# A change to a kernel

A Trainium2 kernel in Tile for eight cores. Each change is traced through the code before it is run; then its result is given, and at the end why.

## The inputs

From the reference program:

~~~python
kernel_name = 'mk_early_fusion_d1_tok_img768_r4_2d7279'
~~~

The reference program's inputs, by name, type and shape, before any split over the cores:

~~~text
x: bfloat16 [32, 3, 224, 224]
txt: bfloat16 [32, 77, 192]
L0_tok_W: bfloat16 [192, 768]
L0_tok_b: bfloat16 [192]
L0_ffn_fc1_w: bfloat16 [768, 192]
L0_ffn_fc1_b: bfloat16 [768]
L0_ffn_fc2_w: bfloat16 [192, 768]
L0_ffn_fc2_b: bfloat16 [192]
L0_ffn_gate_pair: bfloat16 [6, 2, 192]
L0_ffn_atom_in_w: bfloat16 [5, 768, 192]
L0_ffn_atom_in_b: bfloat16 [5, 768]
L0_ffn_atom_out_w: bfloat16 [5, 192, 768]
L0_ffn_atom_out_b: bfloat16 [5, 192]
L0_ffn_balance_bias: bfloat16 [6, 2]
~~~

## The kernel

This version passes the check below. Parts that the changes do not touch are left out, as marked.

~~~python
from concourse import mybir, bass
from concourse.libnrt import PhysicalAddress, get_dma_mask_from_physical, logical_to_physical_core_id
BF = mybir.dt.bfloat16
F32 = mybir.dt.float32
ALU = mybir.AluOpType
AF = mybir.ActivationFunctionType
AX = mybir.AxisListType
EPS = 1e-5
RN = 192.0 ** -0.5
NEG = -30000.0
SC = 1.0 / (192.0 ** 0.5)
ORDER = """
tok00:P0 tok01:P0 hs00:A0 tok10:P0 hs01:A0 st00:G2 st01:V0 pw00:G0 tok11:P0 hs10:A0 t2st:V0 pw01:G0 n00:V0 t2pw:G0
gh0:S0 n01:V0 gh1:S0 st10:G2 T00:P0 hs11:A0 gh3:S0 Te00:V0 T01:P0 cg0:A0 gy0:S0 st11:V0 wfc10:P0 pw10:G0 gy1:S0 Te01:A1
wfc11:P0 gh2:S0 n10:V0 pw11:G0 S1:P0 wfc1e1:A0 t2n:V0 cg0p:G0 gy3:S0 T10:P0 wfc1e0:A0 n11:V0 S0:P0 gy2:S0 mx1:V0 Te10:A1
ldw:S0 T11:P0 t2T:P0 wfc21:P0 Te11:A1 cTe:G0 t2Te:V0 mx0:V0 E1:A0 S2:P0 wfc2e1:V1 E0:A0 PT1:P0 S3:P0 mx2:V0 PTe1:A0
PT0:P0 mx3:V0 E2:A0 P1:P0 wfc20:P0 pr1:V0 PTe0:A0 cS:P0 E3:A0 PT2:P0 P0:P0 PTe2:V1 s21:A0 hb1:G0 cmx:V0 P2:P0 pr0:V0
PT3:P0 wfc2e0:A0 t2S:P0 sm1:G2 pr2:V0 waout:P0 cE:A0 s20:A0 cPT:P0 pq1:G0 cPTe:V0 t2mx:V0 PTe3:A0 cP:P0 wain:P0 s22:A0
sm0:G2 n21:V0 waoute:A0 cpr:V0 Y1:P0 pq0:G0 cs2:A0 Ye1:V1 t2E:A0 csm:V0 sm2:G2 f111:P0 tbl:A0 n20:V0 t2PT:P0 f110:P0
cpw2:G0 waine:V1 Y0:P0 P3:P0 chb:G0 Ye0:A0 cn2:V0 f112:P0 pq2:G0 cd:V0 csq:A0 f100:P0 cyx:G0 ge11:A0 t2PTe:V1 cg1:G0
f102:P0 n22:V0 ge12:A0 f101:P0 ge10:A0 pr3:V0 Y2:P0 ge00:A0 f21:P0 Ye2:V1 s23:A0 hb0:G0 ctanh:A0 ge01:A0 cg2:V0 ge02:A0
hb2:G0 cG:P0 f120:P0 ob1:A1 cGe:V0 sm3:V0 f122:P0 bc:G0 hb3:G0 ge20:A0 f121:P0 ge22:A0 f20:P0 pq3:G0 ge21:A0 send1:G0
n23:V0 t2P:P0 ob0:A1 Y3:P0 t2pr:V0 f22:P0 send0:G0 Ye3:A0 t2hb:G0 f130:P0 ob2:A1 t2pq:G0 ex:P0 ge30:A0 send2:G0 t2n2:V0
f132:P0 exg:A0 ws:V0 t2Y:P0 ge32:A0 ex2:P0 t2Ye:V0 f131:P0 exp:V0 f1t:P0 ge31:A0 get:A0 f23:P0 sendp:G0 f2t:P0 ob3:V0
send3:G0 obt:V0 sendt:G0 fin:P0 fo:V0
"""
ROWS = ("core_a", "core_b", "hbm")
def input_shard_spec():
    return {
        "x": (ROWS, None, None, None),
        "txt": (ROWS, None, None),
        "L0_ffn_atom_in_w": (None, ROWS, None),
        "L0_ffn_atom_in_b": (None, ROWS),
        "L0_ffn_atom_out_w": (None, None, ROWS),
    }
def kernel(tc, ins, outs):
    nc = tc.nc
# ... lines 38 to 43 left out
    land2 = nc.dram_tensor("land_t", [8, 68, 192], BF)
    GROUPS = [list(range(8))]
    with (
        tc.sbuf_pool(name="sb", bufs=1) as sb,
        tc.sbuf_pool(name="wk", bufs=3) as wk,
        tc.psum_pool(name="ps", bufs=8) as pp,
    ):
        def psum(shape, dtype=F32):
            return pp.tile(shape, dtype, name="pst", tag="ps")
        V, A, G, T = nc.vector, nc.scalar, nc.gpsimd, nc.tensor
        lands = [sb.tile([128, 8, 2, 192], BF, name=f"land{b}") for b in range(4)]
        PE, ACT, DVE, POOL, SP = mybir.EngineType.PE, mybir.EngineType.Activation, mybir.EngineType.DVE, mybir.EngineType.Pool, mybir.EngineType.SP
        ones = sb.tile([128, 128], BF, name="ones")
        V.memset(ones[:], 1.0)
        ident = sb.tile([128, 128], BF, name="ident")
        V.memset(ident[:], 0.0)
        pl = sb.tile([128, 8, 2, 192], BF, name="pl")
        wsb = sb.tile([96, 2, 2048], BF, name="wsb")
        txtb = sb.tile([125, 2, 192], BF, name="txtb")
        xs = sb.tile([112, 2, 4096], BF, name="xs")
        h_t2 = sb.tile([128, 192], BF, name="h_t2")
        gt = sb.tile([24, 2, 192], BF, name="gt")
        bb = sb.tile([24, 2], BF, name="bb")
        ain_s = sb.tile([96, 992], BF, name="ain_s")
        aout_s = sb.tile([96, 992], BF, name="aout_s")
        ainT = sb.tile([97, 992], BF, name="ainT")
        aoutT = sb.tile([97, 5, 192], BF, name="aoutT")
        fc1s = sb.tile([128, 1184], BF, name="fc1s")
        fc2s = sb.tile([96, 2, 768], BF, name="fc2s")
        fc1T = sb.tile([97, 2, 768], BF, name="fc1T")
        fc2T = sb.tile([128, 6, 192], BF, name="fc2T")
        b2bc = sb.tile([128, 192], BF, name="b2bc")
# ... lines 76 to 78 left out
        def load_x(b, h0, h1, eng=nc.sync):
            q, h = b // 2, b % 2
            for c in range(3):
                eng.dma_start(
                    out=xs[64 * h + 16 * c:64 * h + 16 * c + 16, q, 224 * h0:224 * h1].rearrange("p (h w) -> p h w", w=224),
                    in_=x[b, c].rearrange("(h p) w -> p h w", p=16)[:, h0:h1, :])
        for h in range(2):
            nc.gpsimd.dma_start(out=txtb[64 * h + 60:64 * h + 61], in_=tokb[None, None, :].to_broadcast([1, 2, 192]))
        G.affine_select(out=ident[:], in_=ident[:], pattern=[[-1, 128]], compare_op=ALU.not_equal, fill=1.0, base=0, channel_multiplier=1)
        for h in range(2):
            nc.gpsimd.dma_start(out=txtb[64 * h:64 * h + 60], in_=txt[h:4:2, 0:60, :].rearrange("b t d -> t b d"))
        for h0, h1 in ((0, 10), (10, 14)):
            load_x(0, h0, h1, nc.sync)
            load_x(1, h0, h1, nc.scalar)
        load_x(2, 0, 10, nc.sync)
        load_x(3, 0, 10, nc.gpsimd)
        load_x(2, 10, 14, nc.sync)
        nc.sync.dma_start(out=h_t2[:], in_=txt[:, 45:77, :])
        nc.sync.dma_start(out=gt[:], in_=gate[None].to_broadcast([4, 6, 2, 192]))
        nc.sync.dma_start(out=bb[:], in_=balb[None].to_broadcast([4, 6, 2]))
        nc.sync.dma_start(out=fc1s[:, 0:1152], in_=fc1w.rearrange("(p i) d -> p (i d)", i=6))
        nc.sync.dma_start(out=fc2s[:], in_=fc2w.rearrange("(k p) h -> p k h", p=96))
        nc.sync.dma_start(out=fc1T[96:97, 1, :].rearrange("o (i p) -> o i p", i=6), in_=fc1b[None].rearrange("o (p i) -> o i p", i=6))
        nc.sync.dma_start(out=b2bc[:], in_=fc2b[None].to_broadcast([128, 192]))
        V.memset(pl[:, 0:7].bitcast(F32), 0.0)
        V.memset(wsb[:].rearrange("p k (a f) -> p k a f", a=2)[:, :, :, 768:1024].bitcast(F32), 0.0)
        for k in range(2):
            V.tensor_copy(wsb[:, k, 1024:1792], wsb[:, k, 0:768])
        e0 = sb.tile([128, 128], BF, name="e0")
        V.memset(e0[:], 0.0)
        for h in range(2):
            G.affine_select(out=e0[:], in_=e0[:], pattern=[[0, 128]], compare_op=ALU.not_equal, fill=1.0, base=-60 - 64 * h, channel_multiplier=1)
        zero = sb.tile([128, 128], BF, name="zero")
        V.memset(zero[:], 0.0)
        mR = sb.tile([128, 128], BF, name="mR")
        G.affine_select(out=mR[:], in_=zero[:], pattern=[[-1, 128]], compare_op=ALU.is_ge, fill=NEG, base=0, channel_multiplier=1)
        def sub_mask(name, P, blk, nb, lo=0):
            t = sb.tile([P, P], BF, name=name)
            G.affine_select(out=t[:].rearrange("p (b n) -> p b n", b=nb), in_=mR[0:P, 0:P].rearrange("p (b n) -> p b n", b=nb),
                            pattern=[[blk, nb], [0, blk]], compare_op=ALU.is_ge, fill=NEG, base=blk - 1, channel_multiplier=-1)
            if lo:
                G.memset(t[:].rearrange("p (b n) -> p b n", b=nb)[:, :, 0:lo], NEG)
            return t
        mRc = sub_mask("mRc", 24, 6, 4)
        e1 = sb.tile([128, 128], BF, name="e1")
# ... lines 124 to 128 left out
        gsend = sb.tile([128, 4, 24], BF, name="gsend")
        V.memset(gsend[:], 0.0)
        hid = sb.tile([97, 384], BF, name="hid")
        yv = [sb.tile([128, 2, 224], BF, name=f"yv{b}") for b in range(4)]
        yvt = sb.tile([128, 224], BF, name="yvt")
        yvc = sb.tile([24, 194], BF, name="yvc")
# ... lines 135 to 139 left out
        y2s = [sb.tile([128, 2, 224], BF, name=f"y2s{b}") for b in range(4)]
        y2st = sb.tile([128, 224], BF, name="y2st")
        for t in y2s:
            V.memset(t[:, :, 192:224], 0.0)
        V.memset(y2st[:, 192:224], 0.0)
        V.memset(ain_s[:, 960:992], 0.0)
        V.memset(aout_s[:, 960:992], 0.0)
        V.memset(fc1s[:, 1152:1184], 0.0)
        V.memset(ainT[0:96, 960:992], 0.0)
        y2T = [sb.tile([97, 2, 256], BF, name=f"y2T{b}") for b in range(4)]
        y2Tt = sb.tile([97, 2, 68], BF, name="y2Tt")
        perm = [[sb.tile([128, 128], BF, name=f"perm{j}{tt}") for tt in range(2)] for j in range(2)]
        sel = sb.tile([128, 68], BF, name="sel")
        load_x(3, 10, 14, nc.gpsimd)
        G.memset(pl[:, 7].bitcast(F32), 0.0)
        parts = sb.tile([128, 2, 192], BF, name="parts")
        ev = sb.tile([128, 4, 8, 24], BF, name="ev")
        WT = sb.tile([128, 16, 192], BF, name="WT")
        warm_in = sb.tile([128, 2], F32, name="warm_in")
        V.memset(warm_in[:], 0.0)
        nh = sb.tile([128, 2], F32, name="nh")
        V.memset(nh[:], -0.5)
        ph = sb.tile([128, 2], F32, name="ph")
        V.memset(ph[:], 0.5)
        def warm():
            w = psum([128, 512])
            for _ in range(8):
                T.matmul(w[:].rearrange("p (a b) -> p a b", a=4), lhsT=ones[:], rhs=ones[:, None, :].to_broadcast([128, 4, 128]), start=True, stop=True)
            V.memset(parts[:].bitcast(F32), 0.0)
            A.activation(warm_in[:, 1:2], warm_in[:, 0:1], AF.Exp)
        def w_tok():
            for g in range(4):
                pw_ps = psum([128, 4, 192], BF)
                for u in range(4):
                    pw = 4 * g + u
                    for k in range(2):
                        T.transpose(pw_ps[:, u, 96 * k:96 * k + 96], wsb[:, k, pw:pw + 2033:16], ident[0:96, 0:96])
                V.tensor_copy(WT[:, 4 * g:4 * g + 4, :], pw_ps[:])
        def hot(n):
            w = psum([128, 512])
            for _ in range(n):
                T.matmul(w[:].rearrange("p (a b) -> p a b", a=4), lhsT=ones[:], rhs=ones[:, None, :].to_broadcast([128, 4, 128]), start=True, stop=True)
        C, S, ST = {}, {}, {}
        ITEMS = [(it[:-3], it[-2], int(it[-1])) for it in ORDER.split()]
        OPT = {name: o for name, _, o in ITEMS}
        def stage(*names):
            def deco(fn):
                for nm_ in names:
                    ST[nm_[0]] = lambda e, a=nm_[1:]: fn(*a, e)
                return fn
            return deco
        def evict(e, dst, src):
            (A.copy if e == "A" else V.tensor_copy)(dst, src)
        def ln_tiles(key, n):
            S["ln", key] = tuple(sb.tile([128, n], F32, name=f"ln{key}_{u}") for u in range(4))
        junk = sb.tile([128, 192], BF, name="junk")
        def ln_sums(key, j, src, P, dst=None):
            su, q = S["ln", key][0:2]
            if dst is not None:
                A.activation(dst, src, AF.Copy, accum_out=su[:P, j:j + 1])
            A.activation(junk[:P], src, AF.Square, scale=RN, accum_out=q[:P, j:j + 1])
        def ln_mid(key, P, srcs, o):
            su, q, m, t = (a[:P] for a in S["ln", key])
            n = q.shape[1]
            if o == 0:
                st = sb.tile([128, n, 6], F32, name=f"st{key}")
                mv = sb.tile([128, n, 2], F32, name=f"mv{key}")
                for j in range(n):
                    V.bn_stats(st[:P, j], srcs[j])
                for j in range(n):
                    V.bn_aggr(mv[:P, j], st[:P, j])
                V.tensor_scalar(q[:, :, None], mv[:P, :, 1:2], EPS, None, ALU.add)
                S["mean", key] = [mv[:P, j, 0:1] for j in range(n)]
                return
            S["mean", key] = [m[:, j:j + 1] for j in range(n)]
            if o == 1:
                V.tensor_scalar(m, su, 1.0 / 192, None, ALU.mult)
                V.scalar_tensor_tensor(t, su, 1.0 / 192 ** 2, su, ALU.mult, ALU.mult)
                V.tensor_tensor(q, q, t, ALU.subtract)
                V.tensor_scalar(q, q, 0.0, EPS, ALU.max, ALU.add)
            else:
                G.tensor_scalar(m, su, 1.0 / 192, None, ALU.mult)
                G.tensor_tensor(t, m, m, ALU.mult)
                G.tensor_tensor(q, q, t, ALU.subtract)
                G.tensor_scalar(q, q, 0.0, EPS, ALU.max, ALU.add)
        def ln_pow(key, P):
            q = S["ln", key][1][:P]
            G.tensor_tensor(q, q, nh[:P, 0:q.shape[1]], ALU.pow)
        def normalize(dst, src, key, j, P):
            V.tensor_scalar(dst, src, S["mean", key][j], S["ln", key][1][:P, j:j + 1], ALU.subtract, ALU.mult)
        def rowmax_neg(src, dst):
            V.tensor_reduce(dst, src, AX.X, ALU.max, negate=True)
        @stage(("wfc10", 0), ("wfc11", 1))
        def _(k, e):
            p = psum([128, 6, 128], BF)
            for i in range(6):
                o = 192 * i + 96 * k
                T.transpose(p[:, i, :], fc1s[:, o:o + 128], ident[:])
            S["wfc1", k] = p
        @stage(("wfc1e0", 0), ("wfc1e1", 1))
        def _(k, e):
            evict(e, fc1T[0:96, k, :], S["wfc1", k][0:96].rearrange("p i c -> p (i c)"))
        @stage(("wfc20", 0), ("wfc21", 3))
        def _(i0, e):
            p = psum([128, 3, 192], BF)
            for i in range(3):
                for k in range(2):
                    T.transpose(p[:, i, 96 * k:96 * k + 96], fc2s[:, k, i0 + i:768:6], ident[0:96, 0:96])
            S["wfc2", i0] = p
        @stage(("wfc2e0", 0), ("wfc2e1", 3))
        def _(i0, e):
            evict(e, fc2T[:, i0:i0 + 3, :], S["wfc2", i0][:])
        @stage(("wain", ain_s), ("waout", aout_s))
        def _(src, e):
            p = psum([128, 10, 96], BF)
            for a in range(10):
                T.transpose(p[:, a, :], src[:, 96 * a:96 * a + 128], ident[0:96, 0:96])
            S["w", id(src)] = p
        @stage(("waine",))
        def _(e):
            evict(e, ainT[0:96, 0:960].rearrange("p (a d) -> p a d", a=10), S["w", id(ain_s)][0:96])
        @stage(("waoute",))
        def _(e):
            evict(e, aoutT[0:96].rearrange("p a (k d) -> p (a k) d", k=2), S["w", id(aout_s)][0:96])
        yx = sb.tile([24, 2, 98], BF, name="yxc")
        hcs = sb.tile([24, 192], F32, name="hc")
        h2c = sb.tile([24, 192], F32, name="h2c")
        h2cb = sb.tile([24, 192], BF, name="h2cb")
        yf = sb.tile([24, 192], F32, name="yfc")
        rg = sb.tile([24, 2], F32, name="rgc")
        ry = sb.tile([24, 1], F32, name="ryc")
        dt = sb.tile([24, 2], F32, name="dtc")
        dd = sb.tile([24, 6], F32, name="ddc")
        junkc = sb.tile([24, 192], F32, name="junkc")
        ln_tiles("c2", 1)
        @stage(*[(f"gh{b}", b) for b in range(4)])
        def _(b, e):
            nc.sync.dma_start(out=hcs[6 * b:6 * b + 6], in_=hs[b][0:6, 0, :])
        @stage(*[(f"gy{b}", b) for b in range(4)])
        def _(b, e):
            nc.sync.dma_start(out=yvc[6 * b:6 * b + 6, 0:193], in_=yv[b][0:6, 0, 0:193])
        @stage(("csm",))
        def _(e):
            ln_mid("c2", 24, [h2c[:]], OPT["csm"])
        @stage(("cpw2", "c2"))
        def _(key, e):
            ln_pow(key, 24)
        @stage(("cS",))
        def _(e):
            s = C["s"] = psum([24, 24])
            T.matmul(s[:], lhsT=ident[0:24, 0:24], rhs=mRc[:], start=True, stop=False)
            for k in range(2):
                T.matmul(s[:], lhsT=yTc[:, k, :], rhs=yTc[:, k, :], start=False, stop=(k == 1))
        yTc = sb.tile([96, 2, 24], BF, name="yTc")
        @stage(("cTe",))
        def _(e):
            for q in range(2):
                G.tensor_copy(yTc[:].rearrange("p k (q h n) -> p k q h n", q=2, h=2)[:, :, q], yT[q][:, :, :, 0:6])
        nmc = sb.tile([24, 1], F32, name="nmc")
        Pc = sb.tile([24, 24], BF, name="Pc")
        PTc = sb.tile([24, 24], BF, name="PTc")
        rsc = sb.tile([24, 1], F32, name="rsc")
        @stage(("cmx",))
        def _(e):
            rowmax_neg(C["s"][:], nmc[:])
            V.tensor_scalar(nmc[:], nmc[:], SC, None, ALU.mult)
        @stage(("cE",))
        def _(e):
            A.activation(Pc[:], C["s"][:], AF.Exp, bias=nmc[:], scale=SC)
        @stage(("cPT",))
        def _(e):
            C["pt"] = psum([24, 24], BF)
            T.transpose(C["pt"][:], Pc[:], ident[0:24, 0:24])
        @stage(("cPTe",))
        def _(e):
            V.tensor_copy(PTc[:], C["pt"][:])
        @stage(("cP",))
        def _(e):
            C["pv"] = psum([24, 193])
            T.matmul(C["pv"][:], lhsT=PTc[:], rhs=yvc[:, 0:193], start=True, stop=True)
        @stage(("cpr",))
        def _(e):
            pv = C["pv"]
            V.reciprocal(rsc[:], pv[:, 192:193])
            V.scalar_tensor_tensor(h2c[:], pv[:, 0:192], rsc[:], hcs[:], ALU.mult, ALU.add, accum_out=S["ln", "c2"][0][:24, 0:1])
        @stage(("cs2",))
        def _(e):
            if OPT["csm"]:
                ln_sums("c2", 0, h2c[:], 24)
        @stage(("chb",))
        def _(e):
            G.tensor_copy(h2cb[:], h2c[:])
        @stage(("cn2",))
        def _(e):
            normalize(yf[:], h2c[:], "c2", 0, 24)
        @stage(("cyx",))
        def _(e):
            G.tensor_copy(yx[:, :, 0:96], yf[:].rearrange("p (k f) -> p k f", k=2))
        @stage(("csq",))
        def _(e):
            A.activation(junk[:24], yf[:], AF.Square, accum_out=ry[:])
        @stage(("cg0",))
        def _(e):
            for r in range(2):
                A.activation(junk[:24], gt[:, r, :], AF.Square, accum_out=rg[:, r:r + 1])
        @stage(("cg0p",))
        def _(e):
            G.tensor_scalar(rg[:], rg[:], 1e-24, None, ALU.max)
            G.tensor_tensor(rg[:], rg[:], nh[0:24, 0:2], ALU.pow)
        @stage(("cd",))
        def _(e):
            for r in range(2):
                V.scalar_tensor_tensor(junkc[:], yf[:], 1.0, gt[:, r, :], ALU.mult, ALU.mult, accum_out=dt[:, r:r + 1])
        @stage(("cg1",))
        def _(e):
            G.tensor_scalar(ry[:], ry[:], 1e-24, None, ALU.max)
            G.tensor_tensor(ry[:], ry[:], nh[0:24, 0:1], ALU.pow)
            G.tensor_tensor(dt[:], dt[:], rg[:], ALU.mult)
            G.tensor_tensor(dt[:], dt[:], ry[:].to_broadcast([24, 2]), ALU.mult)
            G.tensor_tensor(dt[:], dt[:], bb[:], ALU.add)
            G.tensor_tensor(dd[:, 0:1], dt[:, 0:1], dt[:, 1:2], ALU.subtract)
        @stage(("ctanh",))
        def _(e):
            A.activation(dd[:, 2:3], dd[:, 0:1], AF.Tanh, scale=0.5)
        @stage(("cg2",))
        def _(e):
            V.scalar_tensor_tensor(dd[:, 1:2], dd[:, 2:3], -1.0, dd[:, 2:3], ALU.mult, ALU.max)
            V.tensor_scalar(dd[:, 3:4], dd[:, 1:2], 0.5, 0.5, ALU.mult, ALU.add)
            V.scalar_tensor_tensor(yx[:, 0, 96:97], dd[:, 0:1], 0.0, dd[:, 3:4], ALU.is_ge, ALU.mult)
            V.scalar_tensor_tensor(yx[:, 0, 97:98], dd[:, 0:1], 0.0, dd[:, 3:4], ALU.is_lt, ALU.mult)
        @stage(("cG",))
        def _(e):
            pt2 = C["G"] = psum([98, 4, 24], BF)
            for k in range(2):
                T.transpose(pt2[0:96, 2 + k, :], h2cb[:, 96 * k:96 * k + 96], ident[0:24, 0:24])
            for k in range(2):
                T.transpose(pt2[0:98, k, :], yx[:, k, :], ident[0:24, 0:24])
        @stage(("cGe",))
        def _(e):
            V.tensor_copy(gsend[0:98, 0:2, :], C["G"][0:98, 0:2, :])
            V.tensor_copy(gsend[0:96, 2:4, :], C["G"][0:96, 2:4, :])
        yT = [sb.tile([96, 2, 2, 256], BF, name=f"yTq{q}") for q in range(2)]
        yTt = sb.tile([96, 2, 128], BF, name="yTt")
        hs = [sb.tile([128, 2, 192], F32, name=f"hs{b}") for b in range(4)]
        h2 = [sb.tile([128, 2, 192], F32, name=f"h2_{b}") for b in range(4)]
        h2b = [sb.tile([128, 2, 192], BF, name=f"h2b_{b}") for b in range(4)]
        h2t = sb.tile([128, 192], F32, name="h2t")
        h2bt = sb.tile([128, 192], BF, name="h2bt")
        nms = [sb.tile([128, 2], F32, name=f"nm{b}") for b in range(5)]
        rss = [sb.tile([128, 2, 1], F32, name=f"rs{b}") for b in range(5)]
        Ps = [sb.tile([128, 384], BF, name=f"P{b}") for b in range(5)]
        PTs = [sb.tile([128, 3, 128], BF, name=f"PT{b}") for b in range(5)]
        QJ = [(q, j) for q in range(2) for j in range(2)]
# ... lines 393 to 399 left out
        def _(q, j, e):
            s0 = 2048 * j
            hp = [psum([128, 192]) for _ in range(2)]
            for pw in range(16):
                for h in range(2):
                    T.matmul(hp[h][:], lhsT=xs[64 * h:64 * h + 48, q, s0 + pw:s0 + 2048:16], rhs=WT[64 * h:64 * h + 48, pw, :],
                             start=(pw == 0), stop=False, tile_position=(64 * h, 0))
            for h in range(2):
                T.matmul(hp[h][:], lhsT=(e0, e1)[j][64 * h:64 * h + 61, :], rhs=txtb[64 * h:64 * h + 61, q, :], start=False, stop=True, tile_position=(64 * h, 0))
            S["hp", q, j] = hp
        @stage(*[(f"hs{q}{j}", q, j) for q, j in QJ])
        def _(q, j, e):
            for h in range(2):
                if OPT[f"st{q}{j}"]:
                    ln_sums(f"k{q}{j}", h, S["hp", q, j][h][:], 128, hs[2 * q + h][:, j, :])
                else:
                    A.copy(hs[2 * q + h][:, j, :], S["hp", q, j][h][:])
        @stage(*[(f"st{q}{j}", q, j) for q, j in QJ])
        def _(q, j, e):
            ln_mid(f"k{q}{j}", 128, [t[:] for t in S["hp", q, j]], OPT[f"st{q}{j}"])
        @stage(*[(f"pw{q}{j}", q, j) for q, j in QJ])
        def _(q, j, e):
            ln_pow(f"k{q}{j}", 128)
        @stage(*[(f"n{q}{j}", q, j) for q, j in QJ])
        def _(q, j, e):
            for h in range(2):
                normalize(yv[2 * q + h][:, j, 0:192], hs[2 * q + h][:, j, :], f"k{q}{j}", h, 128)
        @stage(*[(f"T{q}{j}", q, j) for q, j in QJ])
        def _(q, j, e):
            pt = S["T", q, j] = psum([128, 2, 2, 128], BF)
            for h in range(2):
                for k in range(2):
                    T.transpose(pt[:, k, h, :], yv[2 * q + h][:, j, 96 * k:96 * k + 128], ident[:])
        @stage(*[(f"Te{q}{j}", q, j) for q, j in QJ])
        def _(q, j, e):
            evict(e, yT[q][:, :, :, 128 * j:128 * j + 128], S["T", q, j][0:96])
        @stage(*[(f"S{b}", b) for b in range(4)])
        def _(b, e):
            y = yT[b // 2][:, :, b % 2, :]
            s = S["s", b] = psum([128, 384])
            T.matmul(s[:, 0:128], lhsT=ident[:], rhs=mR[:], start=True, stop=False)
            for k in range(2):
                T.matmul(s[:, 0:128], lhsT=y[:, k, 0:128], rhs=y[:, k, 0:128], start=False, stop=(k == 1))
            T.matmul(s[:, 128:384], lhsT=y[:, 0, 128:256], rhs=y[:, 0, :], start=True, stop=False)
            T.matmul(s[:, 256:384], lhsT=ident[:], rhs=mR[:], start=False, stop=False)
            T.matmul(s[:, 128:384], lhsT=y[:, 1, 128:256], rhs=y[:, 1, :], start=False, stop=True)
        @stage(*[(f"mx{b}", b) for b in range(4)])
        def _(b, e):
            s, nm = S["s", b], nms[b]
            rowmax_neg(s[:, 0:128], nm[:, 0:1])
            rowmax_neg(s[:, 128:384], nm[:, 1:2])
            V.tensor_scalar(nm[:], nm[:], SC, None, ALU.mult)
        @stage(*[(f"E{b}", b) for b in range(4)])
        def _(b, e):
            s, nm, P = S["s", b], nms[b], Ps[b]
            A.activation(P[:, 0:128], s[:, 0:128], AF.Exp, bias=nm[:, 0:1], scale=SC)
            A.activation(P[:, 128:384], s[:, 128:384], AF.Exp, bias=nm[:, 1:2], scale=SC)
        @stage(*[(f"PT{b}", b) for b in range(4)], ("t2PT", 4))
        def _(b, e):
            pt = S["pt", b] = psum([128, 3, 128], BF)
            for i in range(3):
                T.transpose(pt[:, i, :], Ps[b][:, 128 * i:128 * i + 128], ident[:])
        @stage(*[(f"PTe{b}", b) for b in range(4)], ("t2PTe", 4))
        def _(b, e):
            evict(e, PTs[b][:], S["pt", b][:])
        @stage(*[(f"P{b}", b) for b in range(4)])
        def _(b, e):
            pv = S["pv", b] = psum([128, 2, 193])
            T.matmul(pv[:, 0, :], lhsT=PTs[b][:, 0, :], rhs=yv[b][:, 0, 0:193], start=True, stop=True)
            for i in range(2):
                T.matmul(pv[:, 1, :], lhsT=PTs[b][:, 1 + i, :], rhs=yv[b][:, i, 0:193], start=(i == 0), stop=(i == 1))
        @stage(*[(f"pr{b}", b) for b in range(4)])
        def _(b, e):
            pv = S["pv", b]
            V.reciprocal(rss[b][:], pv[:, :, 192:193])
            for j in range(2):
                V.scalar_tensor_tensor(h2[b][:, j, :], pv[:, j, 0:192], rss[b][:, j], hs[b][:, j, :], ALU.mult, ALU.add, accum_out=S["ln", f"b{b}"][0][:, j:j + 1])
        @stage(*[(f"s2{b}", b) for b in range(4)])
        def _(b, e):
            if OPT[f"sm{b}"]:
                for j in range(2):
                    ln_sums(f"b{b}", j, h2[b][:, j, :], 128)
        @stage(*[(f"sm{b}", b) for b in range(4)])
        def _(b, e):
            ln_mid(f"b{b}", 128, [h2[b][:, j, :] for j in range(2)], OPT[f"sm{b}"])
        @stage(*[(f"pq{b}", b) for b in range(4)])
        def _(b, e):
            ln_pow(f"b{b}", 128)
        @stage(*[(f"hb{b}", b) for b in range(4)])
        def _(b, e):
            G.tensor_tensor(h2b[b][:], h2[b][:], b2bc[:, None, :].to_broadcast([128, 2, 192]), ALU.add)
        @stage(*[(f"n2{b}", b) for b in range(4)])
        def _(b, e):
            for j in range(2):
                normalize(y2s[b][:, j, 0:192], h2[b][:, j, :], f"b{b}", j, 128)
        @stage(*[(f"Y{b}", b) for b in range(4)])
        def _(b, e):
            pt = S["Y", b] = psum([128, 2, 256], BF)
            for j in range(2):
                for k in range(2):
                    T.transpose(pt[:, k, 128 * j:128 * j + 128], y2s[b][:, j, 96 * k:96 * k + 128], ident[:])
        @stage(*[(f"Ye{b}", b) for b in range(4)])
        def _(b, e):
            evict(e, y2T[b][0:96], S["Y", b][0:96])
        @stage(("t2st",))
        def _(e):
            st = sb.tile([128, 6], F32, name="stt2")
            S["mvt"] = sb.tile([128, 2], F32, name="mvt2")
            V.bn_stats(st[:], h_t2[:])
            V.bn_aggr(S["mvt"][:], st[:])
            V.tensor_scalar(S["ln", "t"][1][:], S["mvt"][:, 1:2], EPS, None, ALU.add)
        @stage(("t2pw",))
        def _(e):
            q = S["ln", "t"][1]
            G.tensor_tensor(q[:], q[:], nh[:, 0:1], ALU.pow)
        @stage(("t2n",))
        def _(e):
            V.tensor_scalar(yvt[:, 0:192], h_t2[:], S["mvt"][:, 0:1], S["ln", "t"][1][:], ALU.subtract, ALU.mult)
        @stage(("t2T",))
        def _(e):
            pt = S["T", "t"] = psum([128, 2, 128], BF)
            for k in range(2):
                T.transpose(pt[:, k, :], yvt[:, 96 * k:96 * k + 128], ident[:])
        @stage(("t2Te",))
        def _(e):
            V.tensor_copy(yTt[:], S["T", "t"][0:96])
        @stage(("t2S",))
        def _(e):
            s = S["s", 4] = psum([128, 384])
            for k in range(2):
                T.matmul(s[:, 256:384], lhsT=yTt[:, k, :], rhs=yTt[:, k, :], start=(k == 0), stop=False)
            T.matmul(s[:, 256:384], lhsT=ident[:], rhs=mR2[:], start=False, stop=True)
            for k in range(2):
                for b in range(4):
                    T.matmul(s[32 * b:32 * b + 32, 0:256], lhsT=yTt[:, k, 32 * b:32 * b + 32], rhs=yT[b // 2][:, k, b % 2, :],
                             start=(k == 0), stop=(k == 1), tile_position=(0, 32 * b))
        @stage(("t2mx",))
        def _(e):
            nm = nms[4]
            rowmax_neg(S["s", 4][:], nm[:, 0:1])
            V.tensor_scalar(nm[:, 0:1], nm[:, 0:1], SC, None, ALU.mult)
        @stage(("t2E",))
        def _(e):
            A.activation(Ps[4][:], S["s", 4][:], AF.Exp, bias=nms[4][:, 0:1], scale=SC)
        @stage(("t2P",))
        def _(e):
            pv = S["pv", 4] = psum([128, 193])
            T.matmul(pv[:], lhsT=PTs[4][:, 2, :], rhs=yvt[:, 0:193], start=True, stop=False)
            for tt in range(2):
                for b in range(4):
                    T.matmul(pv[32 * b:32 * b + 32, :], lhsT=PTs[4][:, tt, 32 * b:32 * b + 32], rhs=yv[b][:, tt, 0:193],
                             start=False, stop=(tt == 1), tile_position=(0, 32 * b))
        @stage(("t2pr",))
        def _(e):
            pv = S["pv", 4]
            st = sb.tile([128, 6], F32, name="stt3")
            S["mvt3"] = sb.tile([128, 2], F32, name="mvt3")
            V.reciprocal(rss[4][:, 0], pv[:, 192:193])
            V.scalar_tensor_tensor(h2t[:], pv[:, 0:192], rss[4][:, 0], h_t2[:], ALU.mult, ALU.add)
            V.bn_stats(st[:], h2t[:])
            V.bn_aggr(S["mvt3"][:], st[:])
            V.tensor_scalar(S["ln", "t2"][1][:], S["mvt3"][:, 1:2], EPS, None, ALU.add)
        @stage(("t2pq",))
        def _(e):
            q = S["ln", "t2"][1]
            G.tensor_tensor(q[:], q[:], nh[:, 0:1], ALU.pow)
        @stage(("t2hb",))
        def _(e):
            G.tensor_tensor(h2bt[:], h2t[:], b2bc[:], ALU.add)
        @stage(("t2n2",))
        def _(e):
            V.tensor_scalar(y2st[:, 0:192], h2t[:], S["mvt3"][:, 0:1], S["ln", "t2"][1][:], ALU.subtract, ALU.mult)
        @stage(("t2Y",))
        def _(e):
            pt = S["Y", "t"] = psum([128, 2, 128], BF)
            for k in range(2):
                T.transpose(pt[:, k, :], y2st[:, 96 * k:96 * k + 128], ident[:])
        @stage(("t2Ye",))
        def _(e):
            for k in range(2):
                evict(e, y2Tt[0:96, k, :].rearrange("p (b n) -> p b n", b=4), S["Y", "t"][0:96, k, :].rearrange("p (b n) -> p b n", b=4)[:, :, 15:32])
        ob = [sb.tile([128, 2, 192], BF, name=f"ob{b}") for b in range(4)]
        ob2 = sb.tile([68, 192], BF, name="obt")
        gm = [sb.tile([128, 6, 256], BF, name=f"gm{b}") for b in range(4)]
        gmt = sb.tile([128, 6, 68], BF, name="gmt")
        def ffn1(key, N, yy, i0, per):
            f = S["f", key] = psum([128, per, N])
            for i in range(per):
                for k in range(2):
                    K = 96 + k
                    T.matmul(f[:, i, :], lhsT=fc1T[0:K, k, 128 * (i0 + i):128 * (i0 + i) + 128], rhs=yy[0:K, k, :], start=(k == 0), stop=(k == 1))
        BI = [(b, i) for b in range(4) for i in range(3)]
        @stage(*[(f"f1{b}{i}", b, i) for b, i in BI])
        def _(b, i, e):
            ffn1((b, i), 256, y2T[b], 2 * i, 2)
        @stage(*[(f"ge{b}{i}", b, i) for b, i in BI])
        def _(b, i, e):
            A.activation(gm[b][:, 2 * i:2 * i + 2, :], S["f", (b, i)][:], AF.Gelu)
        @stage(("f1t",))
        def _(e):
            ffn1("t", 68, y2Tt, 0, 6)
        @stage(("get",))
        def _(e):
            A.activation(gmt[:], S["f", "t"][:], AF.Gelu)
        @stage(("tbl",))
        def _(e):
            A.activation(warm_in[:, 1:2], warm_in[:, 0:1], AF.Gelu)
        @stage(*[(f"f2{b}", b) for b in range(4)])
        def _(b, e):
            o = S["o", b] = psum([128, 2, 192])
            for j in range(2):
                for tt in range(2):
                    T.matmul(o[:, j, :], lhsT=perm[j][tt][:], rhs=h2b[b][:, tt, :], start=(tt == 0), stop=False)
                for i in range(6):
                    T.matmul(o[:, j, :], lhsT=gm[b][:, i, j:j + 255:2], rhs=fc2T[:, i, :], start=False, stop=(i == 5))
        @stage(*[(f"ob{b}", b) for b in range(4)])
        def _(b, e):
            evict(e, ob[b][:], S["o", b][:])
        @stage(("f2t",))
        def _(e):
            o = S["o", "t"] = psum([68, 192])
            T.matmul(o[:], lhsT=sel[:], rhs=h2bt[:], start=True, stop=False)
            for i in range(6):
                T.matmul(o[:], lhsT=gmt[:, i, :], rhs=fc2T[:, i, :], start=False, stop=(i == 5))
        @stage(("obt",))
        def _(e):
            V.tensor_copy(ob2[:], S["o", "t"][:])
        evt = ev[:].rearrange("p k r (b n) -> p k (r b) n", n=6)
        ws = sb.tile([128, 2, 2], F32, name="ws")
        @stage(("ex",))
        def _(e):
            tw = C["tw"] = psum([128, 2, 2])
            for n in range(6):
                p0 = 32 * (n % 4)
                T.matmul(tw[p0:p0 + 32, n // 4, :], lhsT=evt[:, 0, :, n], rhs=ident[:, 96:98], start=True, stop=True, tile_position=(0, p0))
            hp = C["hx"] = psum([128, 384])
            sets = [(0, slice(0, 2), 0), (1, slice(2, 4), 64), (2, slice(4, 6), 128), (3, slice(0, 5, 2), 192), (4, slice(1, 6, 2), 288)]
            for a, sl, o in sets:
                n = 64 if a < 3 else 96
                for k in range(2):
                    K = 96 + k
                    T.matmul(hp[:, o:o + n], lhsT=ainT[0:K, 192 * a + 96 * k:192 * a + 96 * k + 128], rhs=evt[0:K, k, :, sl].rearrange("p i n -> p n i"), start=(k == 0), stop=(k == 1))
        @stage(("ws",))
        def _(e):
            V.tensor_copy(ws[:, 0, :], C["tw"][:, 0, :])
            V.tensor_copy(ws[0:64, 1, :], C["tw"][0:64, 1, :])
        @stage(("exg",))
        def _(e):
            A.activation(hid[0:96], C["hx"][0:96], AF.Gelu)
        @stage(("ex2",))
        def _(e):
            pA = psum([128, 2, 192])
            pB = psum([64, 2, 192])
            for n in range(6):
                left = n // 2
                right = 3 + n % 2
                lcol = left * 64 + (n % 2) * 32
                rcol = 192 + (n % 2) * 96 + (n // 2) * 32
                tgt = pA if n < 4 else pB
                p0 = 32 * (n % 4)
                for r, (col, dst) in enumerate(((lcol, right), (rcol, left))):
                    T.matmul(tgt[p0:p0 + 32, r, :], lhsT=hid[0:97, col:col + 32], rhs=aoutT[0:97, dst, :], start=True, stop=True, tile_position=(0, p0))
            C["pAB"] = ((pA, 128), (pB, 64))
        @stage(("exp",))
        def _(e):
            tmp = [sb.tile([128, 192], F32, name=f"ext{t}") for t in range(2)]
            for t, (pt, P) in enumerate(C["pAB"]):
                V.tensor_scalar(tmp[t][0:P], pt[0:P, 0, :], ws[0:P, t, 0:1], None, ALU.mult)
            for t, (pt, P) in enumerate(C["pAB"]):
                V.scalar_tensor_tensor(parts[0:P, t, :], pt[0:P, 1, :], ws[0:P, t, 1:2], tmp[t][0:P], ALU.mult, ALU.add)
        @stage(("fin",))
        def _(e):
            f = C["fin"] = psum([128, 2, 192])
            ff = f[:].rearrange("p a b -> p (a b)")
            T.matmul(ff, lhsT=ident[:], rhs=parts[:].rearrange("p a b -> p (a b)"), start=True, stop=False)
            for n in range(6):
                p0 = 32 * (n % 4)
                for k in range(2):
                    T.matmul(f[p0:p0 + 32, n // 4, 96 * k:96 * k + 96], lhsT=evt[0:96, 2 + k, :, n], rhs=ident[0:96, 0:96], start=False, stop=False, tile_position=(0, p0))
            for r in range(1, 8):
                T.matmul(ff, lhsT=ident[:], rhs=pl[:, r].rearrange("p a b -> p (a b)"), start=False, stop=(r == 7))
        @stage(("fo",))
        def _(e):
            f = C["fin"]
            fo = sb.tile([128, 2, 192], BF, name="fo")
            V.tensor_copy(fo[:, 0, :], f[:, 0, :])
            V.tensor_copy(fo[0:64, 1, :], f[0:64, 1, :])
            nc.scalar.dma_start(out=out[:, 0:4, :].rearrange("i n d -> n i d"), in_=fo[:, 0, :])
            nc.scalar.dma_start(out=out[:, 4:6, :].rearrange("i n d -> n i d"), in_=fo[0:64, 1, :])
        def consts2():
            for j in range(2):
                for tt in range(2):
                    V.memset(perm[j][tt][:, 64 - 64 * tt:128 - 64 * tt], 0.0)
                    V.tensor_copy(perm[j][tt][:, 64 * tt:64 * tt + 64], ident[:, j:j + 127:2])
            V.tensor_copy(sel[:].rearrange("p (b n) -> p b n", b=4), ident[:].rearrange("p (b n) -> p b n", b=4)[:, :, 15:32])
            V.memset(hid[96:97], 0.125)
            for t in y2T + [y2Tt]:
                V.memset(t[96:97, 1, :], 1.0)
            V.memset(yx[:, 1, 96:97], 1.0)
            V.memset(yx[:, 1, 97:98], 0.0)
            V.memset(ainT[96:97, :], 0.0)
        @stage(("ldw",))
        def _(e):
            nc.sync.dma_start(out=ain_s[:, 0:960].rearrange("p (a d) -> p a d", a=5), in_=ainw.rearrange("a h d -> h a d"))
            nc.sync.dma_start(out=aout_s[:, 0:960].rearrange("p (a d) -> p a d", a=10), in_=aoutw.rearrange("a (k p) h -> p (a k) h", p=96))
            nc.sync.dma_start(out=ainT[96:97, 0:960].rearrange("p (a k d) -> p a k d", a=5, k=2)[:, :, 1, :], in_=ainb[None])
            nc.sync.dma_start(out=aoutT[96:97], in_=aoutb[None])
        with tc.collective(replica_groups=GROUPS, shared_outs=[ev[:], pl[:]] + [l[:] for l in lands] + [land2[:]], sems=8) as cc:
            def to_rank0(sem, pairs, acq, stores, own=()):
                for arm in tc.SwitchCoreId([POOL, SP], n=128):
                    me = arm.logical % 8
                    base = arm.logical - me
                    def ph_(r):
                        return logical_to_physical_core_id(base + r, arm.node_id_4, trn_type="TRN2")
                    tgt = ph_(0)
                    if me:
                        pa = PhysicalAddress.from_phys(tgt, node_id=arm.node_id_4)
                        mask = get_dma_mask_from_physical(arm.pa.phys, tgt)
                        for dst, src in pairs(me):
                            cc.remote_dma(dst, src, remote_sem=sem, pid=pa.pnc, routing_id=pa.rid, dma_engine_mask=mask, local_sem=cc.sems[7])
                    else:
                        for o, i in own:
                            nc.sync.dma_start(out=o, in_=i)
                        cc.wait_entry_barrier(synchronizes=acq)
                        tot = sum(bin(get_dma_mask_from_physical(ph_(r), tgt)).count("1") for r in range(1, 8))
                        cc.wait_inc(sem, tot * len(pairs(1)), acquire=acq)
                        for o, i in stores:
                            nc.sync.dma_start(out=o, in_=i)
            def bcast():
                inc = cc.remote_dma_broadcast_einops(ev[:], gsend[:], remote_sem=cc.sems[0], repeat="R p k f -> S p k R f")
                cc.wait_inc(cc.sems[0], inc, acquire=[ev[:]])
            def send_parts():
                to_rank0(cc.sems[1], lambda me: [(pl[:, me], parts[:])], [pl[:]], [])
            def send(b):
                if b == "t":
                    to_rank0(cc.sems[6], lambda me: [(land2[me], ob2[:])], [land2[:]],
                             [(out[4:32, 256:273, :].rearrange("b t d -> b (t d)"),
                               land2[1:8].rearrange("r (b t) d -> (r b) (t d)", b=4))],
                             [(out[0:4, 256:273, :], ob2[:])])
                    return
                to_rank0(cc.sems[2 + b],
                         lambda me: [(lands[b][:, me].rearrange("p a d -> p (a d)"), ob[b][:].rearrange("p a d -> p (a d)"))],
                         [lands[b][:]],
                         [(out[4 + b:32:4, 6:256, :].rearrange("r (p a) d -> p r (a d)", a=2), lands[b][3:128, 1:8].rearrange("p r a d -> p r (a d)"))],
                         [(out[b, 6:256, :].rearrange("(p a) d -> p (a d)", a=2), ob[b][3:128].rearrange("p a d -> p (a d)"))])
            def settle():
                srcs = [parts[:], ob2[:]] + [o[:] for o in ob]
                for arm in tc.SwitchCoreId([POOL, SP], n=128):
                    me = arm.logical % 8
                    if me:
                        tgt = logical_to_physical_core_id(arm.logical - me, arm.node_id_4, trn_type="TRN2")
                        n = bin(get_dma_mask_from_physical(arm.pa.phys, tgt)).count("1")
                        cc.wait_inc(cc.sems[7], n * len(srcs), acquire_for_writing=srcs, block_collective=True)
            ST["bc"] = lambda e: bcast()
            ST["sendp"] = lambda e: send_parts()
            for b in (0, 1, 2, 3, "t"):
                ST[f"send{b}"] = lambda e, b=b: send(b)
# ... lines 757 to 764 left out
~~~

## The check

Each version is built for the chip and then run in the instruction-level simulator with its race detector on. The run must end, and the outputs must be finite and agree with the reference within bounds. A version can fail by a data race, a semaphore race, a deadlock, NaN or inf, wrong values, a read of memory that it has not written, or a refusal by the build. The simulator fills memory that was never written with NaN and refuses most reads of bytes that still belong to an earlier tile. Tile gives a tile its slot at its first write; tiles of one tag take their slots in the order in which the code first writes them, while other ready work may be reordered; a deadlock over slots is found when the kernel is built.

## Change 1, to the kernel above

~~~diff
--- before.py
+++ after.py
@@ -10,19 +10,19 @@
 NEG = -30000.0
 SC = 1.0 / (192.0 ** 0.5)
 ORDER = """
-tok00:P0 tok01:P0 hs00:A0 tok10:P0 hs01:A0 st00:G2 st01:V0 pw00:G0 tok11:P0 hs10:A0 t2st:V0 pw01:G0 n00:V0 t2pw:G0
-gh0:S0 n01:V0 gh1:S0 st10:G2 T00:P0 hs11:A0 gh3:S0 Te00:V0 T01:P0 cg0:A0 gy0:S0 st11:V0 wfc10:P0 pw10:G0 gy1:S0 Te01:A1
-wfc11:P0 gh2:S0 n10:V0 pw11:G0 S1:P0 wfc1e1:A0 t2n:V0 cg0p:G0 gy3:S0 T10:P0 wfc1e0:A0 n11:V0 S0:P0 gy2:S0 mx1:V0 Te10:A1
-ldw:S0 T11:P0 t2T:P0 wfc21:P0 Te11:A1 cTe:G0 t2Te:V0 mx0:V0 E1:A0 S2:P0 wfc2e1:V1 E0:A0 PT1:P0 S3:P0 mx2:V0 PTe1:A0
-PT0:P0 mx3:V0 E2:A0 P1:P0 wfc20:P0 pr1:V0 PTe0:A0 cS:P0 E3:A0 PT2:P0 P0:P0 PTe2:V1 s21:A0 hb1:G0 cmx:V0 P2:P0 pr0:V0
-PT3:P0 wfc2e0:A0 t2S:P0 sm1:G2 pr2:V0 waout:P0 cE:A0 s20:A0 cPT:P0 pq1:G0 cPTe:V0 t2mx:V0 PTe3:A0 cP:P0 wain:P0 s22:A0
-sm0:G2 n21:V0 waoute:A0 cpr:V0 Y1:P0 pq0:G0 cs2:A0 Ye1:V1 t2E:A0 csm:V0 sm2:G2 f111:P0 tbl:A0 n20:V0 t2PT:P0 f110:P0
-cpw2:G0 waine:V1 Y0:P0 P3:P0 chb:G0 Ye0:A0 cn2:V0 f112:P0 pq2:G0 cd:V0 csq:A0 f100:P0 cyx:G0 ge11:A0 t2PTe:V1 cg1:G0
-f102:P0 n22:V0 ge12:A0 f101:P0 ge10:A0 pr3:V0 Y2:P0 ge00:A0 f21:P0 Ye2:V1 s23:A0 hb0:G0 ctanh:A0 ge01:A0 cg2:V0 ge02:A0
-hb2:G0 cG:P0 f120:P0 ob1:A1 cGe:V0 sm3:V0 f122:P0 bc:G0 hb3:G0 ge20:A0 f121:P0 ge22:A0 f20:P0 pq3:G0 ge21:A0 send1:G0
-n23:V0 t2P:P0 ob0:A1 Y3:P0 t2pr:V0 f22:P0 send0:G0 Ye3:A0 t2hb:G0 f130:P0 ob2:A1 t2pq:G0 ex:P0 ge30:A0 send2:G0 t2n2:V0
-f132:P0 exg:A0 ws:V0 t2Y:P0 ge32:A0 ex2:P0 t2Ye:V0 f131:P0 exp:V0 f1t:P0 ge31:A0 get:A0 f23:P0 sendp:G0 f2t:P0 ob3:V0
-send3:G0 obt:V0 sendt:G0 fin:P0 fo:V0
+tok00:P0 tok01:P0 hs00:A0 tok10:P0 hs01:A0 st00:V1 st01:V0 pw00:G0 tok11:P0 hs10:A0 t2st:V0 pw01:G0 n00:V0 t2pw:G0
+gh1:S0 n01:V0 gh3:S0 st10:G2 T00:P0 hs11:A0 gy0:S0 Te00:V0 T01:P0 st11:V0 gh0:S0 wfc11:P0 Te01:A1 pw10:G0 gy1:S0
+wfc1e1:A0 gh2:S0 S1:P0 n10:V0 pw11:G0 cg0:A0 wfc21:P0 mx1:V0 gy3:S0 S0:P0 wfc2e1:A0 gy2:S0 cg0p:G0 n11:V0 wfc20:P0 E1:A0
+ldw:S0 T10:P0 mx0:V0 T11:P0 Te10:A1 PT1:P0 wfc10:P0 Te11:V0 PTe1:A0 cTe:G0 t2n:V0 E0:A0 S2:P0 wfc1e0:V1 wfc2e0:A0 P1:P0
+mx2:V0 PT0:P0 PTe0:A0 t2T:P0 cS:P0 pr1:V0 E2:A0 P0:P0 S3:P0 cmx:V0 s21:A0 hb1:G0 pr0:V0 PT2:P0 wain:P0 PTe2:A0 sm1:G2
+mx3:V0 cE:A0 P2:P0 s20:A0 cPT:P0 t2Te:V0 cPTe:V0 pr2:V0 pq1:G0 E3:A0 t2S:P0 cP:P0 waine:A0 sm0:G2 PT3:P0 n21:V0 pq0:G0
+t2mx:V0 PTe3:A0 Y1:P0 s22:A0 waout:P0 Ye1:V1 P3:P0 cpr:V0 hb0:G0 t2E:A0 f111:P0 cs2:A0 n20:V0 tbl:A0 f110:P0 chb:G0
+csm:V0 sm2:G2 Y0:P0 f112:P0 Ye0:V1 ge11:A0 waoute:V1 f100:P0 cpw2:G0 ge10:A0 pr3:V0 f102:P0 hb2:G0 ge12:A0 f101:P0
+ge00:A0 cn2:V0 s23:A0 pq2:G0 f21:P0 cd:V0 csq:A0 ge02:A0 cyx:G0 n22:V0 cg1:G0 ge01:A0 sm3:V0 Y2:P0 ob1:A1 f20:P0 Ye2:V1
+pq3:G0 ctanh:A0 cg2:V0 f121:P0 send1:G0 ob0:A1 n23:V0 cG:P0 t2PT:P0 f122:P0 ge21:A0 send0:G0 cGe:V0 t2PTe:V1 bc:G0
+hb3:G0 Y3:P0 ge22:A0 t2P:P0 Ye3:V1 f120:P0 ge20:A0 f131:P0 t2pr:V0 f132:P0 ge31:A0 f130:P0 ge32:A0 f22:P0 t2pq:G0
+ge30:A0 t2hb:G0 t2n2:V0 f2B:P0 ob2:A1 send2:G0 ex:P0 obB:V0 f23:P0 ws:V0 exg:A0 ex2:P0 ob3:V0 t2Y:P0 exa:A0 send3:G0
+exp:V0 t2Ye:A1 f1t:P0 sendp:G0 fin0:P0 get:A0 f2t:P0 obt:V0 sendt:G0 fin:P0 fo:V0
 """
 ROWS = ("core_a", "core_b", "hbm")
 def input_shard_spec():
@@ -57,7 +57,7 @@
         V.memset(ones[:], 1.0)
         ident = sb.tile([128, 128], BF, name="ident")
         V.memset(ident[:], 0.0)
-        pl = sb.tile([128, 8, 2, 192], BF, name="pl")
+        pl = sb.tile([96, 8, 2, 192], BF, name="pl")
         wsb = sb.tile([96, 2, 2048], BF, name="wsb")
         txtb = sb.tile([125, 2, 192], BF, name="txtb")
         xs = sb.tile([112, 2, 4096], BF, name="xs")
@@ -100,7 +100,6 @@
         nc.sync.dma_start(out=fc2s[:], in_=fc2w.rearrange("(k p) h -> p k h", p=96))
         nc.sync.dma_start(out=fc1T[96:97, 1, :].rearrange("o (i p) -> o i p", i=6), in_=fc1b[None].rearrange("o (p i) -> o i p", i=6))
         nc.sync.dma_start(out=b2bc[:], in_=fc2b[None].to_broadcast([128, 192]))
-        V.memset(pl[:, 0:7].bitcast(F32), 0.0)
         V.memset(wsb[:].rearrange("p k (a f) -> p k a f", a=2)[:, :, :, 768:1024].bitcast(F32), 0.0)
         for k in range(2):
             V.tensor_copy(wsb[:, k, 1024:1792], wsb[:, k, 0:768])
@@ -151,8 +150,7 @@
         perm = [[sb.tile([128, 128], BF, name=f"perm{j}{tt}") for tt in range(2)] for j in range(2)]
         sel = sb.tile([128, 68], BF, name="sel")
         load_x(3, 10, 14, nc.gpsimd)
-        G.memset(pl[:, 7].bitcast(F32), 0.0)
-        parts = sb.tile([128, 2, 192], BF, name="parts")
+        parts = sb.tile([96, 2, 192], BF, name="parts")
         ev = sb.tile([128, 4, 8, 24], BF, name="ev")
         WT = sb.tile([128, 16, 192], BF, name="WT")
         warm_in = sb.tile([128, 2], F32, name="warm_in")
@@ -165,7 +163,6 @@
             w = psum([128, 512])
             for _ in range(8):
                 T.matmul(w[:].rearrange("p (a b) -> p a b", a=4), lhsT=ones[:], rhs=ones[:, None, :].to_broadcast([128, 4, 128]), start=True, stop=True)
-            V.memset(parts[:].bitcast(F32), 0.0)
             A.activation(warm_in[:, 1:2], warm_in[:, 0:1], AF.Exp)
         def w_tok():
             for g in range(4):
@@ -604,17 +601,17 @@
         @stage(("tbl",))
         def _(e):
             A.activation(warm_in[:, 1:2], warm_in[:, 0:1], AF.Gelu)
-        @stage(*[(f"f2{b}", b) for b in range(4)])
-        def _(b, e):
-            o = S["o", b] = psum([128, 2, 192])
-            for j in range(2):
+        @stage(*[(f"f2{b}", b, (0, 1)) for b in range(3)], ("f23", 3, (0,)), ("f2B", 3, (1,)))
+        def _(b, js, e):
+            o = S["o", b, js[-1]] = psum([128, 2, 192])
+            for j in js:
                 for tt in range(2):
                     T.matmul(o[:, j, :], lhsT=perm[j][tt][:], rhs=h2b[b][:, tt, :], start=(tt == 0), stop=False)
                 for i in range(6):
                     T.matmul(o[:, j, :], lhsT=gm[b][:, i, j:j + 255:2], rhs=fc2T[:, i, :], start=False, stop=(i == 5))
-        @stage(*[(f"ob{b}", b) for b in range(4)])
-        def _(b, e):
-            evict(e, ob[b][:], S["o", b][:])
+        @stage(*[(f"ob{b}", b, 0, 2) for b in range(3)], ("ob3", 3, 0, 1), ("obB", 3, 1, 2))
+        def _(b, a, z, e):
+            evict(e, ob[b][:, a:z, :], S["o", b, z - 1][:, a:z, :])
         @stage(("f2t",))
         def _(e):
             o = S["o", "t"] = psum([68, 192])
@@ -625,13 +622,13 @@
         def _(e):
             V.tensor_copy(ob2[:], S["o", "t"][:])
         evt = ev[:].rearrange("p k r (b n) -> p k (r b) n", n=6)
-        ws = sb.tile([128, 2, 2], F32, name="ws")
+        ws = sb.tile([96, 2, 2], F32, name="ws")
         @stage(("ex",))
         def _(e):
             tw = C["tw"] = psum([128, 2, 2])
             for n in range(6):
-                p0 = 32 * (n % 4)
-                T.matmul(tw[p0:p0 + 32, n // 4, :], lhsT=evt[:, 0, :, n], rhs=ident[:, 96:98], start=True, stop=True, tile_position=(0, p0))
+                p0 = 32 * (n // 2)
+                T.matmul(tw[p0:p0 + 32, n % 2, :], lhsT=evt[:, 0, :, n], rhs=ident[:, 96:98], start=True, stop=True, tile_position=(0, p0))
             hp = C["hx"] = psum([128, 384])
             sets = [(0, slice(0, 2), 0), (1, slice(2, 4), 64), (2, slice(4, 6), 128), (3, slice(0, 5, 2), 192), (4, slice(1, 6, 2), 288)]
             for a, sl, o in sets:
@@ -641,51 +638,49 @@
                     T.matmul(hp[:, o:o + n], lhsT=ainT[0:K, 192 * a + 96 * k:192 * a + 96 * k + 128], rhs=evt[0:K, k, :, sl].rearrange("p i n -> p n i"), start=(k == 0), stop=(k == 1))
         @stage(("ws",))
         def _(e):
-            V.tensor_copy(ws[:, 0, :], C["tw"][:, 0, :])
-            V.tensor_copy(ws[0:64, 1, :], C["tw"][0:64, 1, :])
+            V.tensor_copy(ws[:], C["tw"][0:96])
         @stage(("exg",))
         def _(e):
             A.activation(hid[0:96], C["hx"][0:96], AF.Gelu)
         @stage(("ex2",))
         def _(e):
-            pA = psum([128, 2, 192])
-            pB = psum([64, 2, 192])
+            C["px"] = [psum([96, 2, 192]) for _ in range(2)]
             for n in range(6):
                 left = n // 2
                 right = 3 + n % 2
                 lcol = left * 64 + (n % 2) * 32
                 rcol = 192 + (n % 2) * 96 + (n // 2) * 32
-                tgt = pA if n < 4 else pB
-                p0 = 32 * (n % 4)
+                tgt = C["px"][n % 2]
+                p0 = 32 * (n // 2)
                 for r, (col, dst) in enumerate(((lcol, right), (rcol, left))):
                     T.matmul(tgt[p0:p0 + 32, r, :], lhsT=hid[0:97, col:col + 32], rhs=aoutT[0:97, dst, :], start=True, stop=True, tile_position=(0, p0))
-            C["pAB"] = ((pA, 128), (pB, 64))
+        ext = [sb.tile([96, 192], F32, name=f"ext{t}") for t in range(2)]
+        @stage(("exa",))
+        def _(e):
+            A.activation(ext[1][:], C["px"][1][:, 0, :], AF.Copy, scale=ws[:, 1, 0:1])
         @stage(("exp",))
         def _(e):
-            tmp = [sb.tile([128, 192], F32, name=f"ext{t}") for t in range(2)]
-            for t, (pt, P) in enumerate(C["pAB"]):
-                V.tensor_scalar(tmp[t][0:P], pt[0:P, 0, :], ws[0:P, t, 0:1], None, ALU.mult)
-            for t, (pt, P) in enumerate(C["pAB"]):
-                V.scalar_tensor_tensor(parts[0:P, t, :], pt[0:P, 1, :], ws[0:P, t, 1:2], tmp[t][0:P], ALU.mult, ALU.add)
+            V.tensor_scalar(ext[0][:], C["px"][0][:, 0, :], ws[:, 0, 0:1], None, ALU.mult)
+            for t in range(2):
+                V.scalar_tensor_tensor(parts[:, t, :], C["px"][t][:, 1, :], ws[:, t, 1:2], ext[t][:], ALU.mult, ALU.add)
+        @stage(("fin0",))
+        def _(e):
+            f = C["fin"] = psum([96, 2, 192])
+            T.matmul(f[:].rearrange("p a b -> p (a b)"), lhsT=ident[0:96, 0:96], rhs=parts[:].rearrange("p a b -> p (a b)"), start=True, stop=False)
+            for n in range(6):
+                p0 = 32 * (n // 2)
+                for k in range(2):
+                    T.matmul(f[p0:p0 + 32, n % 2, 96 * k:96 * k + 96], lhsT=evt[0:96, 2 + k, :, n], rhs=ident[0:96, 0:96], start=False, stop=False, tile_position=(0, p0))
         @stage(("fin",))
         def _(e):
-            f = C["fin"] = psum([128, 2, 192])
-            ff = f[:].rearrange("p a b -> p (a b)")
-            T.matmul(ff, lhsT=ident[:], rhs=parts[:].rearrange("p a b -> p (a b)"), start=True, stop=False)
-            for n in range(6):
-                p0 = 32 * (n % 4)
-                for k in range(2):
-                    T.matmul(f[p0:p0 + 32, n // 4, 96 * k:96 * k + 96], lhsT=evt[0:96, 2 + k, :, n], rhs=ident[0:96, 0:96], start=False, stop=False, tile_position=(0, p0))
+            ff = C["fin"][:].rearrange("p a b -> p (a b)")
             for r in range(1, 8):
-                T.matmul(ff, lhsT=ident[:], rhs=pl[:, r].rearrange("p a b -> p (a b)"), start=False, stop=(r == 7))
+                T.matmul(ff, lhsT=ident[0:96, 0:96], rhs=pl[:, r].rearrange("p a b -> p (a b)"), start=False, stop=(r == 7))
         @stage(("fo",))
         def _(e):
-            f = C["fin"]
-            fo = sb.tile([128, 2, 192], BF, name="fo")
-            V.tensor_copy(fo[:, 0, :], f[:, 0, :])
-            V.tensor_copy(fo[0:64, 1, :], f[0:64, 1, :])
-            nc.scalar.dma_start(out=out[:, 0:4, :].rearrange("i n d -> n i d"), in_=fo[:, 0, :])
-            nc.scalar.dma_start(out=out[:, 4:6, :].rearrange("i n d -> n i d"), in_=fo[0:64, 1, :])
+            fo = sb.tile([96, 2, 192], BF, name="fo")
+            V.tensor_copy(fo[:], C["fin"][:])
+            nc.scalar.dma_start(out=out[:, 0:6, :].rearrange("i (n a) d -> n i (a d)", a=2), in_=fo[:].rearrange("p a d -> p (a d)"))
         def consts2():
             for j in range(2):
                 for tt in range(2):
~~~

### Trace

1. The hunks in order.
- `ORDER`: new sequence. `st00` goes from G2 to V1, `Te11` to V0, and `waine`, `wfc1e0`, `Ye0`, `Ye3` and others change engine. `send1` and `send0` come before `bc`. `f2B`, `obB`, `exa` and `fin0` are new.
- `pl`: 128 to 96 partitions. Both memsets of `pl` go.
- `parts`: 96 partitions. Its memset in `warm` goes.
- `f2`/`ob`: batch 3 is split into two PSUM tiles.
- `ws`, `tw`, `px`: pair n moves to partitions 32*(n//2), slot n%2.
- `exa` on ACT, `exp` on DVE, `fin` split into `fin0` and `fin`, and `fo` with one store.

2. Does the new order keep each write before its read?
- `gy0` follows `n00`, `gy3` and `gy2` follow `n10`, and `gh3` follows `hs10`.
- `S1` and `S0` follow `Te01`. `S2` follows `Te10` and `Te11`, and so does `cTe`. `t2S` follows `t2Te`.
- For b=3: mx3, E3, PT3, PTe3, P3, pr3, sm3, pq3, n23, Y3, Ye3, f131.
- Class chain: cS, cmx, cE, cPT, cPTe, cP, cpr, cs2, csm, cpw2, cn2, cd/csq, cg1, ctanh, cg2, cG, cGe, bc.
- `f21` follows ge11, ge10, ge12. `f20` follows ge00, ge02, ge01. `f2B` follows ge31, ge32, ge30 and `hb3`.
No name is read before its stage.

3. `st00:V1`: `OPT["st00"]` is 1, so `hs00` takes the `ln_sums` branch and fills `su` and `q`. `ln_mid` with o=1 then computes on V from those tiles. The old option 2 used the same two sums. `S["mean", key]` is set before `n00`. It holds.

4. PSUM slots, 8 of tag `ps`, counted live in code order.
- tok00 and tok01 give 4. hs00 frees 2, since option 1 leaves `st00` off the PSUM. tok10 gives 4, st01 frees 2, tok11 gives 4.
- Middle: wfc20, T10, T11, PT1 and wfc10 bring the count to 5. PT2 and wain reach 5 again.
- Peak: f111, f110, Y0 and f112, with waout and P3 still held, make 6.
- Tail: f23 gives tw, hx and o3 pending, at 3 or 4. ex2, t2Y, fin0, f1t and f2t stay below 6.
Eight is never passed, so no slot deadlock follows from the order.

5. Batch 3 split: `f2B` has js=(1,), key ("o",3,1). `obB` has a=1, z=2 and reads key z-1=1. `f23` stores key 0, and `ob3` reads key 0 with slice 0:1. For b=0, js[-1]=1 and z-1=1. `send3` follows both evictions, so `ob[3]` is complete.

6. `ex` at 96 partitions.
- n=0 has p0=0, slot 0. n=3 has p0=32, slot 1. n=5 has p0=64, slot 1. The six outputs cover [0:96, 0:2, :], which is exactly what `ws` copies.
- n=0 and n=1 share bank and quadrant and both start. Per the Trainium skill's page "PSUM — Partial Sum Buffer", a starting matmul clears bits over the bank's quadrants and leaves data; each of these outputs is one finished matmul, so none is lost.
- `px[n%2]` is 2*192*4 = 1536 bytes, inside a bank, and all 96 rows of both r columns are written.

7. Is `exa` legal and ordered? It computes Copy with a `[96,1]` fp32 scale from `ws` on a PSUM source. The skill's ScalarE table page says scale may be a per-partition pointer and the source PSUM. `ws` precedes it in the order. It reads `px[1]`, which `exp` also reads on DVE. `exp` takes `ext[1]` from `exa`, and same-bank accesses of two engines are serialized. `parts[:, t, :]` is written for t=0 and 1 on all 96 rows, so its lost memset is harmless.

8. `fin0` and `fin`: the first matmul starts [96, 384], covering quadrants 0 to 2. The n matmuls add at 32*(n//2), slot n%2, matching `parts`. `C["fin"]` is held across get, f2t and obt, which have other slots. `fo` stores partition 32*m+i, slot a to out row i, token 2m+a: m=2, a=1 is n=5. The sizes are 3*32*384 on both sides.

9. Collective order: `send1` and `send0` now precede `bc`. Rank 0 waits for seven peers' `ob1`. Those peers need nothing from `bc` to reach `send1`. `to_rank0` shows no `wait_inc` on non-root arms, so no cycle appears. The loop that calls the stages and `settle` is left out.

10. Who writes `pl` now? On rank 0, each peer writes `pl[:, me]` for me=1..7, and `cc.wait_inc(... acquire=acq)` orders the read. On cores 1 to 7 the `if me:` arm only sends, with target rank 0, so nobody writes their local `pl`. Is their `fin` skipped? The stage body has no arm: `for r in range(1, 8)` issues the matmul on `pl[:, r]` on every core. The old `V.memset(pl[:, 0:7]...)` and `G.memset(pl[:, 7]...)` gave those cores zeros.

11. Could another write cover it? `sb` has one buffer and `pl` its own name. `bcast` writes only `ev`. `shared_outs` lists `pl`, but a listing moves no bytes. `lands`, also never initialised, are read only inside rank 0's arm, so they give `pl` no cover.

12. Core 1, r=1: `rhs=pl[:, 1]` is the NaN fill, so `C["fin"]` becomes NaN over 96x384. `fo` copies it, and the DMA stores it in `out[:, 0:6, :]` of that core. Rows from 6 on of that core's `out` were already unwritten before, so its final output may not be compared. The NaN in PSUM and `fo` still arises on the way.

13. Ranking: reordering, slots, layout and split accumulation close. The one fault is the missing initialisation of `pl` on seven cores. It occurs on every schedule. It is a never-written read by cause and shows as NaN in the matmul result. The forecast is a non-finite value, with doubt left because rank 0's own result is right.

Verdict before the run: it produces NaN or inf (chance of passing: 40 in 100).

### Result

The version read memory that it had not written, or went out of bounds.

~~~text
concourse.bass_interp.WorkerFailure: Worker process crashed during simulation: 2 (exit code 1), 3 (exit code 1), 4 (exit code 1), 5 (exit code 1), 6 (exit code 1), 7 (exit code 1), 8 (exit code 1)
Worker 2 raised RuntimeError: Attempt to read data for sbuf tensor pl_111 (id: 12) accessed memory that's uninitialized
(The other workers' errors are in this exception's `raised`, and on stderr.)
~~~

## Trying a fix

Steps 10 to 12 found this fault. `pl_111` is the tile `pl`; the seven failing workers, 2 to 8, match the seven cores with no write to it. `fin` reads only slots 1 to 7, so one memset of `pl[:, 1:8]` supplies what the removed lines gave.

~~~diff
--- before.py
+++ after.py
@@ -101,4 +101,5 @@
         nc.sync.dma_start(out=fc1T[96:97, 1, :].rearrange("o (i p) -> o i p", i=6), in_=fc1b[None].rearrange("o (p i) -> o i p", i=6))
         nc.sync.dma_start(out=b2bc[:], in_=fc2b[None].to_broadcast([128, 192]))
+        V.memset(pl[:, 1:8].bitcast(F32), 0.0)
         V.memset(wsb[:].rearrange("p k (a f) -> p k a f", a=2)[:, :, :, 768:1024].bitcast(F32), 0.0)
         for k in range(2):
~~~

Every element that `fin` reads from `pl` is now zero or, on rank 0, a peer's part. The tile keeps its 96 partitions, so no space is added. On rank 0 the memset must precede the peers' writes, as it did in the passing version, under the same entry barrier. The remaining risk is a race or wrong value hidden by the crash, perhaps from `send1` and `send0` moving before `bc`; that weighs little. Chance of passing: 86 in 100.

The patched version passed the check.

The run confirms that, with `pl` slots 1 to 7 zeroed, nothing hidden behind the read fails the check; the patched version was not run on a chip. It cures the fault. It gives up part of the change's removal of memsets, and slot 7 is now cleared on the Vector engine rather than on Pool. Slot 0 stays unwritten, and no printed line reads it. Keeping the `pl` matmuls of `fin` to rank 0 is another place to mend, untested.

## Why change 1 failed

The rule that decides the case, that a plain matmul may not read bytes never written, comes from the check and the message. Before the change the two memsets of `pl` met it on every core.

On a chip the read takes whatever SBUF holds. It reaches only the non-root cores' `out[:, 0:6, :]`, which even when repaired lacks the other cores' `parts`. Rank 0 is unaffected, so likely only the checker objects. The memset makes a discarded sum defined. Which core's output is compared is not printed.

The trace in hindsight. The trace had the cause right, but the forecast outcome, a non-finite value, was wrong: the run stopped at the read. Steps 10 and 11 decided it.

Step 12, "The NaN in PSUM and `fo` still arises on the way": the refused read of `pl` comes first, so no NaN reaches them. Step 13, "shows as NaN in the matmul result": it shows as an uninitialised read.

Step 4, "wfc20, T10, T11, PT1 and wfc10 bring the count to 5": `Te10` has freed T10 by then, and S0 is held until `E0`. The five are wfc20, S0, T11, PT1 and wfc10. The count stands.

Step 11's "lands, also never initialised" rests on left-out lines. The result settles that no left-out line writes all that `fin` reads of `pl` on those workers. The patched version passed, so the new order, the 96-partition layout and the split batch 3 hold in the simulator as the trace expected.

To carry over. When a change removes the memset of a buffer that only remote senders fill, list which cores receive data and whether the reading stage also runs on the others. If it does, and the read is a matmul's as here, expect the simulator to stop at that read rather than to carry NaN onward.
